# A change to a kernel

A Trainium2 kernel in raw Bass. Each change is traced through the code before it is run; then its result is given, and at the end why.

## The inputs

From the reference program:

~~~python
kernel_name = 'mk_macaron_d4_jaxref_r8_2a4abe'
~~~

The reference program's inputs, by name, type and shape:

~~~text
L0_attn_w: float32 [16, 256, 128]
L0_attn_Wq: float32 [128, 128]
L0_attn_Wk: float32 [128, 128]
L0_attn_Wv: float32 [128, 128]
L0_attn_Wr: float32 [128, 128]
L0_attn_u_bias: float32 [16, 8]
L0_attn_v_bias: float32 [16, 8]
L0_ffn_bn_gamma: float32 [128]
L0_ffn_bn_beta: float32 [128]
L0_ffn_w_q: float32 [2048, 128]
L0_ffn_keys_p: float32 [8, 32, 2, 128]
L0_ffn_down: float32 [8192, 128]
L0_ffn_up: float32 [8192, 128]
L1_attn_W_qkv: float32 [384, 128]
L1_attn_W_o: float32 [128, 128]
L1_ffn_wqkv: float32 [2, 128, 1536]
L1_ffn_q_scale: float32 [2, 64]
L1_ffn_k_scale: float32 [2, 64]
L1_ffn_wo: float32 [2, 512, 128]
L1_ffn_ln_g: float32 [2, 128]
L1_ffn_ln_b: float32 [2, 128]
L1_ffn_w1: float32 [2, 128, 682]
L1_ffn_b1: float32 [2, 682]
L1_ffn_w2: float32 [2, 341, 128]
L1_ffn_b2: float32 [2, 128]
L2_attn_W_q: float32 [128, 128]
L2_attn_W_k: float32 [128, 128]
L2_attn_W_v: float32 [128, 128]
L2_attn_b_q: float32 [128]
L2_attn_b_k: float32 [128]
L2_attn_b_v: float32 [128]
L2_ffn_router_w: float32 [128, 64]
L2_ffn_gate_w: float32 [64, 128, 64]
L2_ffn_up_w: float32 [64, 128, 64]
L2_ffn_down_w: float32 [64, 64, 128]
L2_ffn_shared_gate_w: float32 [128, 64]
L2_ffn_shared_up_w: float32 [128, 64]
L2_ffn_shared_down_w: float32 [64, 128]
L3_attn_latent_queries: float32 [1, 64, 16, 8]
L3_attn_W_k: float32 [128, 128]
L3_attn_W_v: float32 [128, 128]
L3_attn_W_g: float32 [1024, 128]
L3_attn_W_p: float32 [128, 128]
L3_ffn_w_gate: int32 [384, 128]
L3_ffn_w_up: int32 [384, 128]
L3_ffn_w_down: int32 [128, 384]
~~~

## The kernel

This version passes the check below. Parts that the changes do not touch are left out, as marked.

~~~python
from contextlib import ExitStack
import numpy as np
import concourse.bass as bass
from concourse import mybir
F32 = mybir.dt.float32
I32 = mybir.dt.int32
U32 = mybir.dt.uint32
ALU = mybir.AluOpType
ACT = mybir.ActivationFunctionType
AX = mybir.AxisListType.X
ds = bass.ds
P = 128
D = 128
NB = 16
L = 256
# ... lines 16 to 99 left out
        loaded = [ph.sem(f"loaded{q}") for q in range(4)]
# ... lines 101 to 167 left out
            loaded, zeroed, shifted, scaled = (ph.sem(n) for n in ("loaded", "zeroed", "shifted", "scaled"))
# ... lines 169 to 229 left out
def full_attention(nc, tag, R, XN, A, W, ident):
    scale = D ** -0.5
    with Phase(nc, tag) as ph:
        xs = ph.sb("xs", [P, L])
# ... lines 234 to 244 left out
        names = ("loaded cleared staged projected v_made v_copied qk_ready scored shifted exped summed shared turned "
                 "turned_copied valued trip_done passed").split()
        sm = {n: ph.sem(n) for n in names}
        with nc.Block() as block:
# ... lines 249 to 255 left out
            def _(pool):
                pool.memset(zeros[:, :], 0.0).then_inc(sm["cleared"], 1)
            @block.tensor
            def _(pe):
                pe.wait_ge(sm["loaded"], 64)
                with pe.Fori(0, NB) as b:
                    pe.wait_ge(sm["trip_done"], b + 1)
                    pe.wait_ge(sm["staged"], b + 1)
                    pe.matmul(PJ[:, 0:L], wq[:, :], xs[:, :], start=True, stop=True)
                    pe.matmul(PJ[:, L:2 * L], wk[:, :], xs[:, :], start=True, stop=True).then_inc(sm["projected"], 1)
                    for t in range(2):
                        o = pe.matmul(VP[:, t * P:(t + 1) * P], xs[:, t * P:(t + 1) * P], wv[:, :], start=True, stop=True)
                    o.then_inc(sm["v_made"], 1)
# ... lines 269 to 277 left out
                    for t in range(2):
# ... lines 279 to 281 left out
                        o.then_inc(sm["valued"], 1)
            @block.scalar
            def _(act):
                act.wait_ge(sm["loaded"], 64)
                with act.Fori(0, NB) as b:
# ... lines 287 to 290 left out
                    act.wait_ge(sm["v_made"], b + 1)
# ... lines 292 to 301 left out
            def _(dve):
                dve.sem_inc(sm["trip_done"], 1)
                dve.wait_ge(sm["loaded"], 64)
                dve.wait_ge(sm["cleared"], 1)
                with dve.Fori(0, NB) as b:
                    seq = ds(b * L, L)
                    dve.wait_ge(sm["trip_done"], b + 1)
                    dve.tensor_copy(xs[:, :], XN[:, seq]).then_inc(sm["staged"], 1)
                    for t in range(2):
                        dve.wait_ge(sm["scored"], 2 * b + t + 1)
                        dve.sem_inc(sm["passed"], 1)
# ... lines 313 to 319 left out
                    dve.wait_ge(sm["valued"], 2 * b + 2)
                    at = R[:, seq].rearrange("p (t q) -> p t q", t=2)
# ... lines 322 to 324 left out
def strip_attention(nc, tag, kind, R, XN, A, W, ident, shifted=None):
    rel = kind == "rel"
    NH, HD, G, WIN = 16, 8, 8, 384
# ... lines 328 to 334 left out
    with Phase(nc, tag) as ph:
        xs = ph.sb("xs", [P, L])
# ... lines 337 to 365 left out
        names = ("loaded cleared prepared staged projected prepped crossed parts_made split spread_qk spread_v strips_qk "
                 "strips_v x_made x_kept scored shifted exped turned et_copied valued ot_kept backed recips normed o_turned o_copied "
                 "final added v_made v_copied rp_made rp_kept rp_split rp_spread rp_ready passed").split()
        sm = {n: ph.sem(n) for n in names}
# ... lines 370 to 387 left out
        with nc.Block() as block:
            @block.sync
            def _(sp):
# ... lines 391 to 404 left out
                def held(sem, value):
                    until(sp, sem, value)
                    sp.sem_inc(sm["passed"], 1)
# ... lines 408 to 429 left out
            def _(pool):
                pool.tensor_copy(xs[:, :], XN[:, 0:L]).then_inc(sm["staged"], 1)
                pool.memset(strips[:, :, :, L:L + 2], 0.0).then_inc(sm["cleared"], 1)
                pool.memset(V[:, :, :, :, :], 0.0).then_inc(sm["cleared"], 1)
                pool.wait_ge(sm["cleared"], 2)
                pool.memset(V[:, :, :, :, HD:HD + 1], 1.0).then_inc(sm["cleared"], 1)
# ... lines 436 to 441 left out
                def stage(n):
                    if not isinstance(n, int) or n > 0:
                        pool.wait_ge(sm["v_made"], n)
                        pool.sem_inc(sm["passed"], 1)
                    pool.tensor_copy(xs[:, :], XN[:, ds(n * L, L)]).then_inc(sm["staged"], 1)
                def in_parts(done, whole_, rests, parts, before):
                    for n in range(3):
                        if n > 0:
                            pool.wait_ge(done, before + 2 * n)
                            pool.sem_inc(sm["passed"], 1)
# ... lines 452 to 456 left out
                def split(n, par):
                    if not rel:
                        pool.wait_ge(sm["parts_made"], 2 * n + 2)
                        pool.tensor_tensor(whole[:, :, :], cross[:, 0, :, :], cross[:, 1, :, :], ALU.add).then_inc(sm["prepped"], 1)
                    pool.wait_ge(sm["prepped"], n + 1)
                    if not isinstance(n, int) or n > 1:
                        pool.wait_ge(sm["spread_qk"], G * (n - 1))
                        if rel:
                            pool.wait_ge(sm["spread_v"], G * (n - 1))
                    pool.sem_inc(sm["passed"], 1)
                    in_parts(sm["split"], whole[:, :, :], (rest1[:, :, :], rest2[:, :, :]),
                             [part[:, par, k, :, :] for k in range(3)], 5 * n)
                split(0, 0)
                stage(1)
                split(1, 1)
                with pool.Fori(0, NB // 2 - 1) as i:
                    for s in range(2):
                        stage(2 * i + s + 2)
                        split(2 * i + s + 2, s)
            @block.tensor
            def _(pe):
# ... lines 478 to 486 left out
                def distance_rows(b, j, t):
# ... lines 488 to 494 left out
                    for at, first, n, row in ((0, 2 * L - own, own, t * P), (own, 0, WIN - own, t * P + 1)):
                        for h in range(2):
                            rows = slice(64 * h, 64 * h + 64)
                            o = pe.matmul(XP[:, h, at:at + n], strips[rows, g, 2, row:row + P], RP[rows, g, first:first + n],
# ... lines 499 to 521 left out
                def spread_out(b, j, which):
# ... lines 523 to 525 left out
                    if which == "qk":
                        until(pe, sm["strips_v" if rel else "strips_qk"], p)
                        until(pe, sm["split"], 5 * n + 5)
# ... lines 529 to 539 left out
                def values(b, j):
# ... lines 541 to 548 left out
                    for c in range(2):
                        first = 0 if rel or c == 0 else P
                        for h in range(4):
                            i = blocks.index((first // P, c))
                            o = pe.matmul(OT[32 * h:32 * h + 32, g // 2 % 2, first:L], V[:, j // G % 2, c, 2 * g - 2 + h, :],
                                          ET[:, j // 2 % 2, h, i:i + 2 - first // P, :], start=c == 0, stop=c == 1)
                    o.then_inc(sm["valued"], 1)
# ... lines 556 to 559 left out
                def project(n, left, right):
                    pe.matmul(EX[:, 0:L], left[:, :], xs[:, :], start=True, stop=True)
                    return pe.matmul(EX[:, L:2 * L], right[:, :], xs[:, :], start=True, stop=True)
                def make_values(n):
                    for t in range(2):
                        o = pe.matmul(EX[:, t * P:(t + 1) * P], xs[:, t * P:(t + 1) * P], wv[:, :], start=True, stop=True)
                    o.then_inc(sm["v_made"], 1)
# ... lines 567 to 570 left out
                def extras(b, j):
                    g, n = j % G, 2 * b + j // G
                    if g == 7 and inside(b, n + 2):
                        until(pe, sm["staged"], n + 3)
# ... lines 575 to 586 left out
                    if g == 4 and inside(b, n - 1):
                        until(pe, sm["normed"], 2 * n)
                        turn_out(n - 1).then_inc(sm["final" if rel else "o_turned"], 1)
                    if g == 5 and inside(b, n - 1) and not rel:
                        until(pe, sm["o_copied"], n)
                        pe.matmul(EX[:, 0:L], wo[:, :], oT[:, :], start=True, stop=True).then_inc(sm["final"], 1)
                    if g == 6 and inside(b, n + 1):
                        until(pe, sm["prepped" if rel else "parts_made"], n + 2 if rel else 2 * n + 4)
                        until(pe, sm["added"], n + 1)
# ... lines 596 to 616 left out
                pe.wait_ge(sm["staged"], 1)
# ... lines 618 to 625 left out
                pe.wait_ge(sm["cleared"], 3)
# ... lines 627 to 630 left out
            def _(act):
# ... lines 632 to 642 left out
                def keep_out(b, n, half):
                    if inside(b, n):
                        until(act, sm["valued"], 4 * n + 2 * half + 2)
# ... lines 646 to 661 left out
                def step(b, j):
# ... lines 663 to 675 left out
                    if g == 7 and inside(b, n + 1):
                        until(act, sm["v_made"], n + 2)
                        until(act, sm["valued"], 4 * n + 2)
# ... lines 679 to 686 left out
            def _(dve):
                dve.sem_inc(sm["added"], 1)
# ... lines 689 to 707 left out
                def shift(b, j, h):
# ... lines 709 to 714 left out
                    for t in range(2):
# ... lines 716 to 718 left out
                        dve.sem_inc(sm["passed"], 1)
                        dve.tensor_tensor_reduce(S[:, j % 2, h, t, 0:keys(t)], SC[:, h, t, 0:keys(t)], add, -scale, 3e38,
                                                 ALU.add, ALU.min, least[:, j % 2, h, t:t + 1]).then_inc(sm["shifted"], 1)
                def keep_turned(b, j, h):
                    if exists(b, j):
                        p = 16 * b + j
                        until(dve, sm["turned"], 2 * p + h + 1)
                        until(dve, sm["valued"], 8 * b + j // 2 - 1)
# ... lines 727 to 731 left out
                def keep_out(b, n, half):
                    if inside(b, n):
                        until(dve, sm["valued"], 4 * n + 2 * half + 2)
                        until(dve, sm["backed"], 2 * n)
                        dve.tensor_copy(OTs[:, 2 * half:2 * half + 2, :], OT[:, :, :]).then_inc(sm["ot_kept"], 1)
                def normalize(n, t):
                    rows = EX[:, :].rearrange("p (h c) -> p h c", h=NH)
                    until(dve, sm["backed"], 2 * n + t + 1)
                    until(dve, sm["final"], n)
                    dve.reciprocal(rec[:, t, :], rows[:, :, HD]).then_inc(sm["recips"], 1)
                    dve.wait_ge(sm["recips"], 2 * n + t + 1)
                    share = rec[:, t, :].rearrange("p (h o) -> p h o", o=1).broadcast_to([P, NH, HD])
                    dve.tensor_tensor(O[:, t, :, :], rows[:, :, 0:HD], share, ALU.mult).then_inc(sm["normed"], 1)
                def prepare(n):
                    until(dve, sm["projected"], n + 1)
                    until(dve, sm["split"], 5 * n)
# ... lines 748 to 756 left out
                def residual(n):
                    until(dve, sm["final"], n + 1)
                    dve.tensor_tensor(R[:, ds(n * L, L)], EX[:, 0:L], R[:, ds(n * L, L)], ALU.add).then_inc(sm["added"], 1)
# ... lines 760 to 787 left out
                    rotate(0, 0)
                    rotate(0, 1)
                steps(dve, step)
def window_attention(nc, tag, R, A, W, ident):
    NH, HD, VW = 8, 64, 512
    BF = mybir.dt.bfloat16
    with Phase(nc, tag) as ph:
        xs = ph.sb("xs", [P, 2, L])
        wq, wk, wv = (ph.sb(n, [P, VW]) for n in ("wq", "wk", "wv"))
        wo = ph.sb("wo", [P, 4, D])
        tab = ph.sb("tab", [P, 2, 2, 2, HD])
        qs = ph.sb("qs", [P, 2, 2, HD])
        band = ph.sb("band", [P, 2, L])
        identb = ph.sb("identb", [P, P], BF)
        mask0, mask1 = ph.sb("mask0", [P, 4, P], BF), ph.sb("mask1", [P, 2, 192], BF)
        back = ph.sb("back", [P, 1])
        sq, m1, m2 = (ph.sb(n, [P, 2, NH, HD]) for n in ("sq", "m1", "m2"))
        ssum, clipped, log, inv, near, fine = (ph.sb(n, [P, 2, 2 * NH]) for n in ("ssum", "clipped", "log", "inv", "near", "fine"))
        qk = ph.sb("qk", [P, 2, 2, NH, HD])
        QKT = ph.sb("QKT", [P, 2, 4, L])
        E0, E1 = ph.sb("E0", [P, NH, P]), ph.sb("E1", [P, NH, L])
        nmax, total, rec = (ph.sb(n, [P, 16]) for n in ("nmax", "total", "rec"))
        ETa, ETb = ph.sb("ETa", [P, 4, P]), ph.sb("ETb", [P, 4, P])
        V = ph.sb("V", [P, 2, 2, NH, HD])
        oT = ph.sb("oT", [P, 2, 4, L])
# ... lines 813 to 819 stand in the diff
        flat = (lambda ap: ap.rearrange("p w (h c) -> p w h c", c=HD))
        def first(n):
            return isinstance(n, int) and n == 0
        def last_one(n):
            return isinstance(n, int) and n == LAST
        def use(n, k):
            if last_one(n) and k > 2:
                k -= 1
            return 1 + 5 * n + k
        def used(n):
            return 2 if first(n) else 1 + 5 * n
        def sequences(engine, body):
            body(0, 0)
            with engine.Fori(0, (NB - 2) // 2) as i:
                for odd in range(2):
                    body(2 * i + 1 + odd, 1 - odd)
            body(LAST, LAST % 2)
        with nc.Block() as block:
            @block.sync
            def _(sp):
                load(sp, wq[:, :], W["q"], sm["loaded"])
                load(sp, wk[:, :], W["k"], sm["loaded"])
                load(sp, wv[:, :], W["v"], sm["loaded"])
                load(sp, wo[:, :, :], W["o"], sm["loaded"])
# ... lines 844 to 849 stand in the diff
                pool.memset(E1[:, :, :], 0.0).then_inc(sm["cleared"], 1)
                pool.memset(back[:, :], 10.0 * float(np.log(2.0))).then_inc(sm["back_set"], 1)
                pool.tensor_copy(identb[:, :], ident[:, :]).then_inc(sm["tables"], 1)
                pool.wait_ge(sm["loaded"], loads)
                pool.wait_ge(sm["cleared"], 2)
                for g in range(4):
                    pool.tensor_copy(mask0[:, g, :], band[:, 0, 0:P]).then_inc(sm["tables"], 1)
                for g in range(2):
# ... lines 858 to 866 stand in the diff
                        pool.wait_ge(sm["turned0"], turned)
                    pool.tensor_tensor(qk[:, t, :, :, :], m1[:, :, :, :], m2[:, :, :, :], ALU.add).then_inc(sm["rotated"], 1)
                def scale(n, t):
                    pool.wait_ge(sm["rotated"], 2 * n + t + 1)
                    pool.wait_ge(sm["refined"], 2 * n + t + 1)
                    one = qk[:, t, :, :, :].rearrange("p w h c -> p (w h) c")
                    share = fine[:, t, :].rearrange("p (h o) -> p h o", o=1).broadcast_to([P, 2 * NH, HD])
                    pool.tensor_tensor(one, one, share, ALU.mult).then_inc(sm["qk_ready"], 1)
                def weigh(n, u):
                    pool.wait_ge(sm["recips"], 3 * n + u + 1)
                    heads = slice(0, 8) if u == 0 else slice(4 + 4 * u, 8 + 4 * u)
                    E = E0[:, :, :] if u == 0 else E1[:, 4 * (u - 1):4 * u, 64:L]
                    n_heads, w = (8, P) if u == 0 else (4, 192)
# ... lines 880 to 901 stand in the diff
                        rotate(n + 1, 1, used(n))
                    weigh(n, 1)
                    if not last_one(n):
                        scale(n + 1, 1)
                        rotate(n + 2, 0, use(n, 2) + 1)
                    weigh(n, 2)
                sequences(pool, sequence)
            @block.tensor
            def _(pe):
                pe.wait_ge(sm["loaded"], loads)
                pe.wait_ge(sm["tables"], 9)
# ... lines 913 to 919 stand in the diff
                    pe.wait_ge(sm["squared"], 2 * n + 3)
                    for t in range(2):
                        last = pe.matmul(PJ[:, t, :], xs[:, par, t * P:(t + 1) * P], wv[:, :], start=True, stop=True)
                    last.then_inc(sm["v_made"], 1)
                def score(n, u):
                    if not (first(n) and u == 0):
                        pe.wait_ge(sm["exped"], 3 * n + u)
                    t, heads, w = (0, 4, P) if u == 0 else (1, 2, 192)
                    base = 0 if u < 2 else 2
                    for b in range(2):
                        m = mask0[:, :, :] if u == 0 else mask1[:, :, :]
                        pe.matmul(S[:, b, 0:heads * w], identb[:, :], m, start=True, stop=False, skip_group_check=True)
                    for g in range(heads):
                        for b in range(2):
                            rows = slice(64 * b, 64 * b + 64)
                            last = pe.matmul(S[:, b, g * w:(g + 1) * w], QKT[rows, 0, base + g, t * P:(t + 1) * P],
                                             QKT[rows, 1, base + g, t * 64:t * 64 + w], start=False, stop=True,
                                             skip_group_check=True)
                    last.then_inc(sm["scored"], 1)
                def turn(bank, at, blocks):
                    if not (isinstance(at, int) and at == 0):
                        pe.wait_ge(sm[f"copied{bank}"], at)
                    for i, block_ in enumerate(blocks):
                        last = pe.transpose(TU[:, bank, i * P:(i + 1) * P], block_, ident[:, :])
                    last.then_inc(sm[f"turned{bank}"], 1)
                def turn_unit(n, u, at):
                    pe.wait_ge(sm["weighed"], 3 * n + u + 1)
# ... lines 947 to 956 left out
                def output(n, par):
                    pe.wait_ge(sm["kept0"], n + 1)
                    pe.wait_ge(sm["kept1"], n + 1)
                    for g in range(4):
                        last = pe.matmul(OV[:, 1, 0:L], wo[:, g, :], oT[:, par, g, :], start=g == 0, stop=g == 3)
                    last.then_inc(sm["final"], 1)
                def attend(n, par, u, at):
                    pe.wait_ge(sm["v_copied"], n + 1)
                    if u == 0 and not first(n):
                        pe.wait_ge(sm["kept0"], n)
                    if u == 1 and not first(n):
                        pe.wait_ge(sm["added"], n)
                    for k in range(2):
                        pe.wait_ge(sm[f"copied{k}"], at + 1)
                    for g in range(4 if u == 0 else 2):
                        pair = g if u == 0 else 2 * (u - 1) + g
                        for c in range(1 if u == 0 else 2):
                            for k in range(2):
                                ET = (ETa, ETb)[k]
                                last = pe.matmul(OV[64 * k:64 * k + 64, min(u, 1), pair * P:(pair + 1) * P],
                                                 V[:, par, c, 2 * pair + k, :], ET[:, g if u == 0 else 2 * g + c, :],
                                                 start=c == 0, stop=u == 0 or c == 1)
                    last.then_inc(sm["valued"], 1)
                project(0, 0, 0)
                pe.wait_ge(sm["squared"], 1)
                project(0, 0, 1)
                pe.wait_ge(sm["squared"], 2)
# ... lines 984 to 986 left out
                pe.wait_ge(sm["copied1"], 1)
# ... lines 988 to 990 left out
                def sequence(n, par):
                    pe.wait_ge(sm["copied0"], used(n))
                    pe.wait_ge(sm["copied1"], used(n))
                    score(n, 1)
                    if not first(n):
                        turn_unit(n - 1, 2, use(n, 0))
                    if not last_one(n):
                        pe.wait_ge(sm["v_copied"], n + 1)
                        project(n + 1, 1 - par, 1)
                    if not first(n):
                        attend(n - 1, 1 - par, 2, use(n, 0))
                    score(n, 2)
                    turn_unit(n, 0, use(n, 1))
                    if not last_one(n):
                        turn_qk(n + 1, 0, use(n, 2))
                        pe.wait_ge(sm["squared"], 2 * n + 4)
                        project(n + 2, par, 0)
                    attend(n, par, 0, use(n, 1))
                    if not last_one(n):
                        pe.wait_ge(sm["copied0"], use(n, 2) + 1)
                        pe.wait_ge(sm["copied1"], use(n, 2) + 1)
                        score(n + 1, 0)
                    turn_unit(n, 1, use(n, 3))
                    if not first(n):
                        output(n - 1, 1 - par)
                    if not last_one(n):
                        values(n + 1, 1 - par)
                        turn_qk(n + 1, 1, use(n, 4))
                    attend(n, par, 1, use(n, 3))
                sequences(pe, sequence)
# ... lines 1021 to 1024 left out
            def _(act):
                act.preload_act_table_set("natural_log_exp_and_others")
                act.wait_ge(sm["back_set"], 1)
                def square(n, t):
                    act.wait_ge(sm["m_made"], 2 * n + t + 1)
                    if not (first(n) and t == 0):
                        act.wait_ge(sm["ssummed"], 2 * n + t)
                    act.activation(sq[:, :, :, :], flat(PJ[:, :, :]), ACT.Square).then_inc(sm["squared"], 1)
                def invert(n, t):
                    act.wait_ge(sm["clipped"], 2 * n + t + 1)
                    act.activation(log[:, t, :], clipped[:, t, :], ACT.Ln, scale=2.0 ** 20).then_inc(sm["logged"], 1)
                    act.wait_ge(sm["logged"], 2 * n + t + 1)
                    if not first(n):
                        act.wait_ge(sm["refined"], 2 * n + t - 1)
                    act.activation(inv[:, t, :], log[:, t, :], ACT.Exp, scale=-0.5, bias=back[:, 0:1]).then_inc(sm["inverted"], 1)
# ... lines 1040 to 1054 left out
                def copy_values(n, par):
                    act.wait_ge(sm["v_made"], n + 1)
                    act.activation(V[:, par, :, :, 0:HD], flat(PJ[:, :, :]), ACT.Copy).then_inc(sm["v_copied"], 1)
                def half(w, t):
                    return QKT[:, w, :, t * P:(t + 1) * P]
                act.wait_ge(sm["cleared"], 2)
# ... lines 1061 to 1070 left out
                def keep_first(n, par):
                    act.wait_ge(sm["valued"], 3 * n + 1)
                    act.activation(oT[:, par, :, 0:P], OV[:, 0, :].rearrange("p (g c) -> p g c", g=4), ACT.Copy).then_inc(sm["kept0"], 1)
                def sequence(n, par):
                    if not first(n):
                        copy(0, use(n, 0), ETa[:, :, :])
                    exponentials(n, 1)
                    if not last_one(n):
                        square(n + 1, 1)
                    copy(0, use(n, 1), ETa[:, :, :])
                    exponentials(n, 2)
                    if not last_one(n):
                        invert(n + 1, 1)
                        copy(1, use(n, 2), half(0, 0))
                        copy(0, use(n, 2), half(1, 0))
                        square(n + 2, 0)
                    copy(0, use(n, 3), ETa[:, :, :])
                    keep_first(n, par)
                    if not last_one(n):
                        exponentials(n + 1, 0)
                        copy(0, use(n, 4), half(1, 1))
                        copy_values(n + 1, 1 - par)
                        invert(n + 2, 0)
                sequences(act, sequence)
                copy(0, use(LAST, 4), ETa[:, :, :])
            @block.vector
            def _(dve):
                dve.wait_ge(sm["tables"], 9)
                def multiply(n, t):
                    dve.wait_ge(sm["qk_made"], 2 * n + t + 1)
                    if not (first(n) and t == 0):
                        dve.wait_ge(sm["rotated"], 2 * n + t)
# ... lines 1103 to 1107 left out
                    dve.tensor_tensor(m2[:, :, :, 32:HD], src[:, :, :, 0:32], table(1, 32, HD), ALU.mult).then_inc(sm["m_made"], 1)
                def sum_squares(n, t):
                    dve.wait_ge(sm["squared"], 2 * n + t + 1)
                    dve.tensor_reduce(ssum[:, t, :], sq[:, :, :, :].rearrange("p w h c -> p (w h) c"), AX, ALU.add).then_inc(sm["ssummed"], 1)
                    dve.wait_ge(sm["ssummed"], 2 * n + t + 1)
                    if not first(n):
                        dve.wait_ge(sm["refined"], 2 * n + t - 1)
                    dve.tensor_scalar(clipped[:, t, :], ssum[:, t, :], 1e-24, None, ALU.max).then_inc(sm["clipped"], 1)
                def refine(n, t):
                    dve.wait_ge(sm["inverted"], 2 * n + t + 1)
                    dve.tensor_tensor(near[:, t, :], inv[:, t, :], inv[:, t, :], ALU.mult).then_inc(sm["doubled"], 1)
                    dve.wait_ge(sm["doubled"], 2 * n + t + 1)
                    dve.scalar_tensor_tensor(near[:, t, :], near[:, t, :], -0.5, clipped[:, t, :], ALU.mult, ALU.mult).then_inc(sm["halved"], 1)
                    dve.wait_ge(sm["halved"], 2 * n + t + 1)
                    if not first(n):
# ... lines 1123 to 1131 left out
                def copy(at, dst):
                    dve.wait_ge(sm["turned1"], at + 1)
                    dve.tensor_copy(dst, TU[:, 1, :].rearrange("p (i c) -> p i c", i=4)).then_inc(sm["copied1"], 1)
                def invert(n, u):
                    dve.wait_ge(sm["exped"], 3 * n + u + 1)
                    heads = slice(0, 8) if u == 0 else slice(4 + 4 * u, 8 + 4 * u)
                    dve.reciprocal(rec[:, heads], total[:, heads]).then_inc(sm["recips"], 1)
                def keep_second(n, par):
                    dve.wait_ge(sm["valued"], 3 * n + 3)
                    dve.tensor_copy(oT[:, par, :, P:L], OV[:, 1, :].rearrange("p (g c) -> p g c", g=4)).then_inc(sm["kept1"], 1)
                def residual(n):
                    dve.wait_ge(sm["final"], n + 1)
                    at = R[:, ds(n * L, L)]
                    dve.tensor_tensor(at, OV[:, 1, 0:L], at, ALU.add).then_inc(sm["added"], 1)
# ... lines 1146 to 1158 left out
                def sequence(n, par):
                    largest(n, 1)
                    invert(n, 0)
                    if not first(n):
                        copy(use(n, 0), ETb[:, :, :])
                    if not last_one(n):
                        refine(n + 1, 0)
                        multiply(n + 1, 1)
                    largest(n, 2)
                    invert(n, 1)
                    copy(use(n, 1), ETb[:, :, :])
                    if not first(n):
                        keep_second(n - 1, 1 - par)
                    if not last_one(n):
                        sum_squares(n + 1, 1)
                        refine(n + 1, 1)
                        multiply(n + 2, 0)
                    if not last_one(n):
                        largest(n + 1, 0)
                    invert(n, 2)
                    copy(use(n, 3), ETb[:, :, :])
                    if not first(n):
                        residual(n - 1)
                    if not last_one(n):
                        sum_squares(n + 2, 0)
                        copy(use(n, 4), queries(1))
                sequences(dve, sequence)
# ... lines 1186 to 1188 left out
def gated_ffn(nc, tag, kind, R, XN, W):
# ... lines 1190 to 1194 left out
    with Phase(nc, tag) as ph:
# ... lines 1196 to 1200 left out
        names = "loaded weights_ready gate_made up_made gated hidden out_made trip_done".split()
        sm = {n: ph.sem(n) for n in names}
# ... lines 1203 to 1208 left out
        with nc.Block() as block:
# ... lines 1210 to 1225 left out
            def _(pe):
# ... lines 1227 to 1229 left out
                with pe.Fori(0, NBLK // U) as g:
# ... lines 1231 to 1237 left out
                    for k in range(U * NC):
                        s, c = k // NC, k % NC
                        x = XN[:, ds((U * g + s) * BLK, BLK)]
# ... lines 1241 to 1265 left out
            def _(dve):
                dve.sem_inc(sm["trip_done"], 1)
# ... lines 1268 to 1272 left out
                with dve.Fori(0, NBLK // U) as g:
                    def residual(s):
                        dve.wait_ge(sm["out_made"], U * g + s + 1)
                        at = ds((U * g + s) * BLK, BLK)
                        if gelu:
                            o = dve.scalar_tensor_tensor(R[:, at], OUT[:, s, :], b2[:, 0:1], R[:, at], ALU.add, ALU.add)
                        else:
                            o = dve.scalar_tensor_tensor(R[:, at], OUT[:, s, :], 0.5, R[:, at], ALU.mult, ALU.add)
# ... lines 1281 to 1301 left out
def latent_attention(nc, tag, X, XN, A, W, ident):
    scale = 8 ** -0.5
    NP_ = 8
    with Phase(nc, tag) as ph:
        xs, xopen = ph.sb("xs", [P, L]), ph.sb("xopen", [P, 2, 64])
# ... lines 1307 to 1323 left out
        names = ("loaded cleared staged k_made v_made parts_made k_ready v_copied scored s1_made smaxed s2_made s_exped "
                 "ssummed sinverted probs p_turned p_copied att_made att_ready g_made gmaxed g1_made g_exped gsummed "
                 "ginverted gates g_turned g_copied weighted w_copied final added").split()
        sm = {n: ph.sem(n) for n in names}
# ... lines 1328 to 1331 left out
        with nc.Block() as block:
            @block.sync
            def _(sp):
# ... lines 1335 to 1339 left out
                sp.wait_ge(sm["cleared"], 1)
# ... lines 1341 to 1343 left out
            def _(pool):
                pool.memset(lat[:, :, :], 0.0).then_inc(sm["cleared"], 1)
# ... lines 1346 to 1355 left out
            def _(pe):
                pe.wait_ge(sm["loaded"], loads)
                def open_sequence(n):
                    pe.wait_ge(sm["staged"], 2 * n + 2)
                    if not isinstance(n, int):
                        pe.wait_ge(sm["added"], n)
                        pe.wait_ge(sm["g1_made"], 4 * n)
                    pe.matmul(PJ[:, 0:L], wk[:, :], xs[:, :], start=True, stop=True)
                    pe.matmul(PJ[:, L:2 * L], wkx[:, :], xs[:, :], start=True, stop=True).then_inc(sm["k_made"], 1)
                    pe.matmul(PV[:, 0:P], xopen[:, :, :], wv[:, :], start=True,
                              stop=True).then_inc(sm["v_made"], 1)
                    for q in range(2):
                        pe.matmul(GA[:, q, :], xs[:, 0:P], wg[:, q * 512:(q + 1) * 512], start=True, stop=True).then_inc(sm["g_made"], 1)
                def scores(n):
# ... lines 1370 to 1377 left out
                    for q in range(2):
                        pe.wait_ge(sm["g1_made"], 4 * n + q + 1)
                        pe.matmul(GA[:, q, :], xs[:, P:L], wg[:, q * 512:(q + 1) * 512], start=True, stop=True).then_inc(sm["g_made"], 1)
                open_sequence(0)
                scores(0)
                with pe.Fori(0, NB) as b:
# ... lines 1384 to 1415 left out
                    pe.matmul(PJ[:, 0:L], wp[:, :], wt[:, :], start=True, stop=True).then_inc(sm["final"], 1)
            @block.scalar
            def _(act):
                def copy_values(n):
                    act.wait_ge(sm["v_made"], n + 1)
# ... lines 1421 to 1448 left out
            def _(dve):
                dve.sem_inc(sm["added"], 1)
                dve.wait_ge(sm["loaded"], loads)
                def stage(q):
                    if not isinstance(q, int):
                        dve.wait_ge(sm["g_made"], 4 * q)
                    dve.tensor_copy(xs[:, :], XN[:, ds(q * L, L)]).then_inc(sm["staged"], 1)
                    for n in range(2):
                        o = dve.tensor_copy(xopen[:, n, :], XN[:, ds(q * L + n * P, 64)])
                    o.then_inc(sm["staged"], 1)
# ... lines 1459 to 1483 left out
                stage(0)
                first_half(0)
                with dve.Fori(0, NB) as b:
                    stage(b + 1)
                    dve.wait_ge(sm["s_exped"], b + 1)
                    dve.tensor_reduce(ssum[:, :], pr[:, :, :], AX, ALU.add).then_inc(sm["ssummed"], 1)
                    dve.wait_ge(sm["ssummed"], b + 1)
# ... lines 1491 to 1503 left out
                    dve.wait_ge(sm["final"], b + 1)
                    at = ds(b * L, L)
                    dve.tensor_tensor(X[:, at], PJ[:, 0:L], X[:, at], ALU.add).then_inc(sm["added"], 1)
def product_key_experts(nc, tag, X, XN, A, W, ident, eps):
    NH, NK, E = 8, 32, 1024
    U = 2
    RING, SG_RING, W_RING = 8, 2, 4
    with Phase(nc, tag) as ph:
# ... lines 1512 to 1531 left out
        names = ("loaded stats moments sds invs scales negs affine fused_made fused_ready normed sim_made sim_copied "
                 "tops cands bests summed sigm weighed w_turned h_made h_on mixed out_made added passed").split()
        sm = {n: ph.sem(n) for n in names}
        loads = 16 * 6
        with nc.Block() as block:
# ... lines 1537 to 1549 left out
            def _(pool):
                def tile(t, s):
                    pool.wait_ge(sm["sim_copied"], t + 1)
                    for h in range(NH):
                        pool.wait_ge(sm["weighed"], NH * t + h + 1)
# ... lines 1555 to 1559 left out
            def _(pe):
# ... lines 1561 to 1568 left out
                def hidden(t):
                    for n in range(8):
                        if n == 4:
                            pe.wait_ge(sm["sim_copied"], t + 1)
                        o = pe.matmul(HT[:, n // 4, n % 4 * P:(n % 4 + 1) * P], down[:, n * P:(n + 1) * P], XN[:, ds(t * P, P)],
# ... lines 1574 to 1576 left out
                def tile(t, s):
# ... lines 1578 to 1580 left out
                    for h in range(NH):
                        if h == 4:
                            pe.wait_ge(sm["added"], t + 1)
                            hidden(t + 1)
                        pe.wait_ge(sm["weighed"], NH * t + h + 1 + RING)
# ... lines 1586 to 1599 left out
            def _(act):
# ... lines 1601 to 1605 left out
                def normed(t):
                    act.activation(xb[:, :], XN[:, ds(t * P, P)], ACT.Identity, bias=col[:, 3:4],
# ... lines 1608 to 1617 left out
                def tile(t, s):
                    for h in range(NH):
# ... lines 1620 to 1624 left out
                        act.wait_ge(sm["weighed"], NH * t + h + 1 + RING - SG_RING)
# ... lines 1626 to 1633 left out
            def _(dve):
                dve.sem_inc(sm["weighed"], RING)
                dve.sem_inc(sm["w_turned"], W_RING)
                dve.sem_inc(sm["mixed"], 2)
                dve.sem_inc(sm["added"], 1)
# ... lines 1639 to 1651 left out
                def best_of_sides(tile, slot):
                    dve.wait_ge(sm["sim_copied"], tile + 1)
                    dve.sem_inc(sm["passed"], 1)
# ... lines 1655 to 1657 left out
                def best_pairs(tile, slot):
# ... lines 1659 to 1663 left out
                    dve.sem_inc(sm["passed"], 1)
# ... lines 1665 to 1667 left out
                def tile(t, s):
                    dve.wait_ge(sm["bests"], t + 1)
                    for h in range(NH):
                        dve.wait_ge(sm["sigm"], NH * t + h + 1)
                        dve.wait_ge(sm["w_turned"], NH * t + h + 1)
                        dve.scalar_tensor_tensor(w[:, h % W_RING, :], S[:, h, :], best[:, s, h, 7:8], SG[:, h % SG_RING, :],
                                                 ALU.is_ge, ALU.mult).then_inc(sm["weighed"], 1)
# ... lines 1675 to 1682 left out
                    at = ds(t * P, P)
                    dve.scalar_tensor_tensor(X[:, at], OUT, 0.5, X[:, at], ALU.mult, ALU.add).then_inc(sm["added"], 1)
# ... lines 1685 to 1700 left out
def route(nc, tag, XN, A, W, ident, rows_dram, place, vals):
    with Phase(nc, tag) as ph:
# ... lines 1703 to 1705 left out
        xs = ph.sb("xs", [P, U, P])
# ... lines 1707 to 1711 left out
        before = ph.sb("before", [P, 2, NE])
        LR, CN = ph.ps("LR", [P, U, 512]), ph.ps("CN", [P, U, 512])
        names = ("loaded staged rows_made rows_copied rows_out scored gmaxed gtopped gopened masks topped lefted "
                 "selected tsums tclips tinvs wsels walls vals_made counted before_made poss places zeroed trip_done passed").split()
        sm = {n: ph.sem(n) for n in names}
        with nc.Block() as block:
            @block.sync
            def _(sp):
                for dst, src in ((wr, W["router"]), (tri, A["tri"]), (ones, A["ones"]), (token, A["token"])):
                    load(sp, dst[:, :], src, sm["loaded"])
                sp.sem_inc(sm["rows_out"], 16)
                with sp.Fori(0, NT // U) as g:
                    for s in range(U):
                        sp.wait_ge(sm["rows_copied"], U * g + s + 1)
                        sp.dma_start(rows_dram[ds((U * g + s) * P, P), :], rows[:, s, :]).then_inc(sm["rows_out"], 16)
                sp.wait_ge(sm["rows_out"], 16 * NT + 16)
            @block.tensor
            def _(pe):
                pe.wait_ge(sm["loaded"], 64)
                pe.wait_ge(sm["zeroed"], 1)
                with pe.Fori(0, NT // U) as g:
                    pe.wait_ge(sm["trip_done"], g + 1)
                    for s in range(U):
                        pe.wait_ge(sm["staged"], U * g + s + 1)
                        pe.matmul(LR[:, s, 0:NE], xs[:, s, :], wr[:, :], start=True, stop=True)
                        pe.transpose(LR[:, s, P:2 * P], xs[:, s, :], ident[:, :]).then_inc(sm["rows_made"], 1)
# ... lines 1738 to 1743 left out
            def _(act):
                with act.Fori(0, NT // U) as g:
                    act.wait_ge(sm["trip_done"], g + 1)
                    act.wait_ge(sm["rows_out"], 16 * U * g + 16)
                    for s in range(U):
                        act.activation(xs[:, s, :], XN[:, ds((U * g + s) * P, P)], ACT.Copy).then_inc(sm["staged"], 1)
# ... lines 1750 to 1755 left out
            def _(dve):
                dve.sem_inc(sm["trip_done"], 1)
                dve.sem_inc(sm["before_made"], 1)
# ... lines 1759 to 1761 left out
                with dve.Fori(0, NT // U) as g:
# ... lines 1763 to 1768 left out
                    for s in range(U):
                        dve.wait_ge(sm["gmaxed"], at(s))
                        dve.sem_inc(sm["passed"], 1)
# ... lines 1772 to 1780 left out
                    for s in range(U):
                        dve.wait_ge(sm["masks"], at(s))
                        dve.sem_inc(sm["passed"], 1)
                        dve.max(top[:, s, :], masked[:, s, :]).then_inc(sm["topped"], 1)
                    for s in range(U):
                        dve.wait_ge(sm["topped"], at(s))
                        dve.sem_inc(sm["passed"], 1)
# ... lines 1788 to 1801 left out
                    for s in range(U):
                        dve.wait_ge(sm["tinvs"], at(s))
                        dve.wait_ge(sm["wsels"], at(s))
                        one = vals[:, ds(U * g + s, 1), :, :].rearrange("p o n c -> p (o n) c")
                        dve.tensor_scalar(one[:, :, 1:3], wsel[:, s, :].rearrange("p (n e) -> p n e", e=2), tinv[:, s:s + 1],
                                          2.5, ALU.mult, ALU.mult).then_inc(sm["walls"], 1)
                        dve.tensor_copy(one[:, :, 0], token[:, ds(U * g + s, 1)].broadcast_to([P, NE // 2])).then_inc(sm["vals_made"], 1)
# ... lines 1809 to 1813 left out
                    for s in range(U):
                        dve.wait_ge(sm["poss"], at(s))
                        o = dve.tensor_tensor(place[:, ds(U * g + s, 1), :].rearrange("p o e -> p (o e)"), pos[:, s, :],
                                              sel[:, s, :], ALU.mult)
                    o.then_inc(sm["trip_done"], 1)
def find_slots(nc, tag, A, place, vals, info):
# ... lines 1820 to 1823 left out
    with Phase(nc, tag) as ph:
        slot1 = ph.sb("slot1", [P, GE, 64])
        R = 6
        hot = ph.sb("hot", [P, R, GE * CAP], BF)
# ... lines 1828 to 1832 left out
        names = "loaded slots zeroed split hots used summed first_sum trip_done".split()
        sm = {n: ph.sem(n) for n in names}
# ... lines 1835 to 1837 left out
        with nc.Block() as block:
# ... lines 1839 to 1844 left out
            def _(dve):
                dve.sem_inc(sm["trip_done"], 1)
                dve.tensor_copy(p9[:, :, 0:3], v3).then_inc(sm["split"], 1)
                dve.wait_ge(sm["split"], 1)
                dve.tensor_tensor(r1, v3, p9[:, :, 0:3], ALU.subtract).then_inc(sm["split"], 1)
                dve.wait_ge(sm["split"], 2)
                dve.tensor_copy(p9[:, :, 3:6], r1).then_inc(sm["split"], 1)
                dve.wait_ge(sm["split"], 3)
                dve.tensor_tensor(r2, r1, p9[:, :, 3:6], ALU.subtract).then_inc(sm["split"], 1)
                dve.wait_ge(sm["split"], 4)
                dve.tensor_copy(p9[:, :, 6:9], r2).then_inc(sm["split"], 1)
                dve.wait_ge(sm["slots"], 1)
                with dve.Fori(0, NE // GE) as g:
                    for n in range(NT):
                        if n >= R:
                            dve.wait_ge(sm["used"], NT * g + n - R + 1)
                        else:
                            dve.wait_ge(sm["trip_done"], g + 1)
                        a = place[:, n, ds(g * GE, GE)].rearrange("p (e o) -> p e o", o=1).broadcast_to([P, GE, CAP])
                        dve.tensor_tensor(hot[:, n % R, :].rearrange("p (e c) -> p e c", e=GE), a, slot1[:, :, :],
# ... lines 1865 to 1871 left out
                    dve.tensor_tensor(info[:, ds(g * NPG, NPG), :], tot[:, :, 0, :], pair_sum[:, :, :],
                                      ALU.add).then_inc(sm["trip_done"], 1)
            @block.tensor
            def _(pe):
                pe.wait_ge(sm["zeroed"], 1)
                pe.wait_ge(sm["split"], 5)
                with pe.Fori(0, NE // GE) as g:
                    pe.wait_ge(sm["trip_done"], g + 1)
                    pe.matmul(IN[:, 0, 0:9 * NPG], zero[:, :], zero[:, 0:9 * NPG], start=True, stop=True, skip_group_check=True)
                    for n in range(NT):
                        pe.wait_ge(sm["hots"], NT * g + n + 1)
                        for q in range(NPG):
                            o = pe.matmul(IN[:, 0, 9 * q:9 * q + 9], hot[:, n % R, q * P:(q + 1) * P],
                                          part[:, n, ds(g * NPG + q, 1), :].rearrange("p o c -> p (o c)"),
# ... lines 1886 to 1890 left out
def run_experts(nc, tag, A, W, ident, rows_dram, info, Eout):
    U = 4
    NPAIR = NE // 2
    with Phase(nc, tag) as ph:
# ... lines 1895 to 1901 left out
        names = ("loaded toks wss own_in idxs turned copied gu_made gated ups hids outs trip_done passed".split()
                 + [f"{what}{s}" for what in ("gathered", "weights") for s in range(U)])
        sm = {n: ph.sem(n) for n in names}
# ... lines 1905 to 1907 left out
        with nc.Block() as block:
            @block.sync
            def _(sp):
                load(sp, own[:, :], A["block64"], sm["own_in"])
                with sp.Fori(0, NPAIR // U) as g:
                    sp.wait_ge(sm["trip_done"], g + 1)
                    for s in range(U):
                        n = U * g + s
                        w = sm[f"weights{s}"]
                        load(sp, wgt[:, s, :, :], gate_w[ds(n, 1)].rearrange("o h e i -> h (o e) i"), w)
                        load(sp, wut[:, s, :, :], up_w[ds(n, 1)].rearrange("o h e i -> h (o e) i"), w)
                        load(sp, wdt[:, s, :], down_w[ds(n, 1)].rearrange("o p h -> (o p) h"), w)
            @block.gpsimd
            def _(pool):
                with pool.Fori(0, NPAIR // U) as g:
                    pool.wait_ge(sm["trip_done"], g + 1)
                    for s in range(U):
                        pool.wait_ge(sm["idxs"], U * g + s + 1)
                        pool.sem_inc(sm["passed"], 1)
# ... lines 1927 to 1956 left out
            def _(dve):
                dve.sem_inc(sm["trip_done"], 1)
# ... lines 1959 to 1964 left out
                with dve.Fori(0, NPAIR // U) as g:
                    dve.wait_ge(sm["trip_done"], g + 1)
                    for s in range(U):
                        dve.tensor_copy(idx[:, s:s + 1], tok[:, ds(U * g + s, 1)]).then_inc(sm["idxs"], 1)
# ... lines 1969 to 1974 left out
                    for s in range(U):
                        dve.wait_ge(sm["outs"], U * g + s + 1)
                        o = dve.tensor_scalar(Eout[:, ds(U * g + s, 1), :].rearrange("p o c -> p (o c)"), IO[:, s, P:2 * P],
                                              ws[:, ds(U * g + s, 1)], None, ALU.mult)
                    o.then_inc(sm["trip_done"], 1)
def combine(nc, tag, X, XN, W, info, Eout):
# ... lines 1981 to 1984 left out
    with Phase(nc, tag) as ph:
        lane = ph.sb("lane", [P, T])
        R = 4
        hot = ph.sb("hot", [P, R, BLK], BF)
# ... lines 1989 to 1993 left out
        names = ("loaded counted g_made u_made gated hids hots used out_made trip_done "
                 "part0 part1 part2 rest1 rest2").split()
        sm = {n: ph.sem(n) for n in names}
        def chunk(ap, c):
            return ap[:, c * CH:(c + 1) * CH, :].rearrange("p n c -> p (n c)")
        with nc.Block() as block:
# ... lines 2000 to 2016 left out
            def _(pe):
                pe.wait_ge(sm["loaded"], 48)
                with pe.Fori(0, NBLK) as g:
                    x = XN[:, ds(g * BLK, BLK)]
# ... lines 2021 to 2023 left out
                    for n in range(NPAIR):
# ... lines 2025 to 2027 left out
                        for k in range(3):
                            o = pe.matmul(OUT[:, :], part[:, k, n, :], hot[:, n % R, :], start=n == 0 and k == 0, stop=False)
# ... lines 2030 to 2048 left out
            def _(dve):
                dve.sem_inc(sm["trip_done"], 1)
                dve.wait_ge(sm["counted"], 1)
                with dve.Fori(0, NBLK) as g:
                    at = ds(g * BLK, BLK)
                    for n in range(NPAIR):
                        if n >= R:
                            dve.wait_ge(sm["used"], NPAIR * g + n - R + 1)
                        else:
                            dve.wait_ge(sm["trip_done"], g + 1)
                        dve.tensor_scalar(hot[:, n % R, :], lane[:, at], info[:, n, 0:1], None, ALU.is_equal).then_inc(sm["hots"], 1)
# ... lines 2060 to 2076 left out
            loaded = ph.sem("loaded")
# ... lines 2078 to 2134 left out
def laid_out(inputs):
# ... lines 2136 to 2148 left out
    q, k, v = np.split(w["L1_attn_W_qkv"], 3, axis=0)
# ... lines 2150 to 2152 left out
    q, k, v = np.split(w["L1_ffn_wqkv"], 3, axis=2)
# ... lines 2154 to 2184 left out
~~~

## The check

Each version is built for the chip and then run in the instruction-level simulator with its race detector on. The run must end, and the outputs must be finite and agree with the reference within bounds. A version can fail by a data race, a semaphore race, a deadlock, NaN or inf, wrong values, a read of memory that it has not written, or a refusal by the build. The simulator fills memory that was never written with NaN and refuses most reads of bytes that still belong to an earlier tile.

## Change 1, to the kernel above

~~~diff
--- before.py
+++ after.py
@@ -813,7 +813,7 @@
         PJ, S, TU, OV = (ph.ps(n, [P, 2, 512]) for n in ("PJ", "S", "TU", "OV"))
         names = ("loaded cleared tables back_set staged qk_made v_made squared m_made ssummed clipped logged inverted "
                  "doubled halved refined rotated qk_ready v_copied scored maxed exped turned0 turned1 copied0 "
-                 "copied1 valued recips weighed kept0 kept1 final added").split()
+                 "copied1 valued recips weighed kept0 kept1 final added passed").split()
         sm = {n: ph.sem(n) for n in names}
         loads = 16 * 7
         LAST = NB - 1
@@ -844,6 +844,18 @@
                 load(sp, tab[:, :, :, :, :], A["xpos_rows"], sm["loaded"])
                 load(sp, qs[:, :, :, :], W["qk_scale_rows"], sm["loaded"])
                 load(sp, band[:, :, :], A["band"], sm["loaded"])
+                def stage(n, par):
+                    sp.dma_start(xs[0:64, par, :], R[0:64, ds(n * L, L)]).then_inc(sm["staged"], 16)
+                    sp.dma_start(xs[64:P, par, 1:L], R[64:P, ds(n * L, L - 1)]).then_inc(sm["staged"], 16)
+                def sequence(n, par):
+                    if not last_one(n):
+                        sp.wait_ge(sm["v_made"], n + 1)
+                        sp.sem_inc(sm["passed"], 1)
+                        stage(n + 2, par)
+                sp.wait_ge(sm["cleared"], 2)
+                stage(0, 0)
+                stage(1, 1)
+                sequences(sp, sequence)
             @block.gpsimd
             def _(pool):
                 pool.memset(xs[:, :, :], 0.0).then_inc(sm["cleared"], 1)
@@ -858,9 +870,6 @@
                     pool.tensor_copy(mask1[:, g, :], band[:, 1, 64:L]).then_inc(sm["tables"], 1)
                 for t in range(2):
                     pool.tensor_tensor(tab[:, t, :, :, :], tab[:, t, :, :, :], qs[:, :, :, :], ALU.mult).then_inc(sm["tables"], 1)
-                def stage(n, par):
-                    pool.tensor_copy(xs[0:64, par, :], R[0:64, ds(n * L, L)]).then_inc(sm["staged"], 1)
-                    pool.tensor_copy(xs[64:P, par, 1:L], R[64:P, ds(n * L, L - 1)]).then_inc(sm["staged"], 1)
                 def rotate(n, t, turned):
                     pool.wait_ge(sm["m_made"], 2 * n + t + 1)
                     if not first(n):
@@ -880,22 +889,12 @@
                     share = rec[:, heads].rearrange("p (h o) -> p h o", o=1).broadcast_to([P, n_heads, w])
                     pool.tensor_tensor(E, E, share, ALU.mult).then_inc(sm["weighed"], 1)
                 pool.wait_ge(sm["tables"], 9)
-                stage(0, 0)
-                stage(1, 1)
-                pool.wait_ge(sm["staged"], 4)
                 rotate(0, 0, 0)
                 scale(0, 0)
                 rotate(0, 1, 0)
                 scale(0, 1)
                 rotate(1, 0, 1)
                 def sequence(n, par):
-                    if not last_one(n):
-                        pool.wait_ge(sm["v_made"], n + 1)
-                        pool.wait_ge(sm["rotated"], 2 * n + 3)
-                        if not first(n):
-                            pool.wait_ge(sm["weighed"], 3 * n)
-                        stage(n + 2, par)
-                        pool.wait_ge(sm["staged"], 2 * n + 6)
                     weigh(n, 0)
                     if not last_one(n):
                         scale(n + 1, 0)
@@ -913,7 +912,7 @@
                 pe.wait_ge(sm["cleared"], 2)
                 def project(n, par, t):
                     x = xs[:, par, t * P:(t + 1) * P]
-                    pe.wait_ge(sm["staged"], 2 * n + 2)
+                    pe.wait_ge(sm["staged"], 32 * n + 32)
                     pe.matmul(PJ[:, 0, :], x, wq[:, :], start=True, stop=True)
                     pe.matmul(PJ[:, 1, :], x, wk[:, :], start=True, stop=True).then_inc(sm["qk_made"], 1)
                 def values(n, par):
~~~

### Trace

**Step 1. The diff, hunk by hunk.**
- Names: a semaphore `passed` is added to the window phase.
- `sync` block: gains `stage`, a `sequence` body, a wait on `cleared` and two prologue stages. It writes `xs`, reads `R`, and raises `staged` by 16 per DMA and `passed` by 1.
- `gpsimd`, definition: the old `stage`, two `tensor_copy` with +1 each, is removed.
- `gpsimd`, body: the prologue stages and `wait_ge(staged, 4)` go. So does the per-sequence block with its waits on `v_made`, `rotated`, `weighed` and `staged`.
- `tensor`: the wait in `project` becomes `32 * n + 32`, from `2 * n + 2`.

**Step 2. New name and operands.** `sm` is built from `names`, so `sm["passed"]` exists, and nothing printed in this phase waits on it. The printed list rises from 36 names to 37, far from 256. The DMAs are SBUF to SBUF, fp32 on both sides, with no cast and no PSUM. Their shapes match: [64, 256] to [64, 256], and [64, 255] to [64, 255]. The destination `xs[64:P, par, 1:L]` starts at an element boundary. Partitions are dim 0 on both sides. These operands are legal for the sync queue.

**Step 3. Does the memset of `xs` come before the DMA writes?** `pool.memset(xs[:, :, :], 0.0)` and the `E1` memset each raise `cleared` by 1. The sync engine has `sp.wait_ge(sm["cleared"], 2)` before `stage(0, 0)`. Both increments are needed for 2, so the zero in column 0 of partitions 64 to 127 is placed and the DMAs land after it. This closes.

**Step 4. The prologue, with numbers.** Sync issues four DMAs with no wait between them:
- A: `xs[0:64, 0, :]`, `staged` +16
- B: `xs[64:P, 0, 1:L]`, `staged` +16
- C: `xs[0:64, 1, :]`, `staged` +16
- D: `xs[64:P, 1, 1:L]`, `staged` +16

The total is 64. PE then runs `project(0, 0, 0)`, which waits `staged >= 32*0 + 32 = 32` and reads `xs[:, 0, 0:128]`, the bytes of A and B.

Question: does 32 prove that A and B landed? Four DMAs can be in flight on one semaphore, and any increments summing to 32 meet the wait: A and B, A and C, C and D, or parts of all four.

The Trainium skill's page on DMA says completion is not FIFO per issuing engine. It warns that two DMAs in flight on one semaphore can let a wait pass on the later one's early engine completions, and asks for one semaphore per in-flight slot. On HWDGE, a DMA using fewer than 16 engines also has its remaining count posted immediately. These 64-partition copies are likely to use all 16, but each engine's +1 is still independent.

Could another wait keep C and D from issuing before A and B are done? On sync, `stage(1, 1)` follows `stage(0, 0)` directly. On PE, the printed waits before the project are `loaded`, `tables >= 9` and `cleared >= 2`; none concerns `xs` staging. The `tables` wait delays PE in time but proves no order with the DMAs. The suspicion stands: the wait for 32 can be met by different increments, and the matmul's read of slot 0 is then unordered with A or B.

**Step 5. What the old code had here.** The old `stage` ran on one compute queue, with increments following its four copies, so `staged >= 2` named the first two. `pool.wait_ge(sm["staged"], 4)` only held the pool. The scaled count 32 keeps the arithmetic but loses that producer order.

**Step 6. Steady state: can `stage(n + 2)` overlap `stage(n + 1)`?** Sync waits `v_made >= n + 1` first.

At n = 0 it needs `values(0)`. That function waits `squared >= 3`, meaning `square(1, 0)`, which rests on `project(1, 1, 0)` and its wait `staged >= 64`. The calls themselves are in lines left out, but the `squared` wait is printed. At 64 all four prologue DMAs are complete, so only the two of `stage(2, 0)` are then in flight, and `project(2, 0, 0)` waits for 96, the whole total.

At n = 7, `v_made >= 8` needs `values(7)`, issued in PE's sequence 6 after `project(8, ...)`, whose wait is 288. All of stages 0 to 8 are done; `stage(9)` brings the total to 320, exactly what `project(9, ...)` asks.

At n = 14, `stage(16)` brings it to 544, and `project(16, 0, 0)` waits 544. At n = 15 nothing is staged. The trouble is confined to the prologue.

**Step 7. Overwriting a slot.** `stage(n + 2, par)` writes the slot that `values(n)` reads. `v_made` is raised by the last of its matmuls, and matmuls complete in program order, so the earlier projections of n are finished too. This write-after-read closes.

**Step 8. Reads of `R`.** `residual(n - 1)` in DVE's sequence n writes columns `(n-1)*L` onward, while sync reads block n + 2 or a later one sync has reached. Sync can run no further ahead than `v_made` allows, and every block is staged before its own residual because `final` depends on its projection. Block 16 reads columns 4096 to 4351; the old code read the same columns, and the width of `R` is in omitted lines, so it is left unjudged.

**Step 9. Waits removed from the pool.**
- `rotated >= 2n + 3`: `scale(n + 1, 0)` carries the same wait, `2(n+1) + 0 + 1`.
- `v_made`: moved to sync.
- `weighed >= 3n`: the next pool operation is `weigh(n, 0)`, on `E0`, while `weigh(n-1, 2)` wrote `E1`. PE still waits on `weighed` for its own reads.
- `staged`: the pool no longer reads or writes `xs` after the memset.

No fault shows. The last sequence has no stage in either version.

**Step 10. Deadlock?** Sync needs only `cleared` and `v_made`; PE needs `staged`. At trip 0, PE reaches `values(0)` on `staged` 64, which the prologue supplies alone. No cycle appears.

**Step 11. Weighing.** The one fault is PE's first wait, `staged >= 32`, with 64 pending from four unordered DMAs. It is a structural ambiguity in which increments satisfy a wait. The unordered read of `xs[:, 0, :]` is its consequence. The ambiguous wait comes before the matmul it guards, so the forecast is a semaphore race. A data-race report on the same spot is the nearest alternative, and a pass is possible only if the detector treats one queue's DMAs as completing in order.

Verdict before the run: it fails with a semaphore race (chance of passing: 10 in 100).

### Result

The version failed with a semaphore race.

~~~text
SemaphoreRace: PE (I-7451) waits for semaphore $104 l1a_att0_staged >= 32, which can be met by SP (I-7239) (incremented it to 16), SP (I-7240) (incremented it to 32) and also by SP (I-7241) (incremented it to 48), SP (I-7242) (incremented it to 64): on hardware the wait may pass after either.
~~~

## Trying a fix

Steps 4 and 11 of the trace found this fault. PE I-7451 is the wait for `staged >= 32`; SP I-7239 and I-7240 are `stage(0, 0)`, and SP I-7241 and I-7242 are `stage(1, 1)`. A repair must order the second pair after the first pair's full 32, on SP, where both are issued.

~~~diff
--- before.py
+++ after.py
@@ -855,4 +855,5 @@
                 sp.wait_ge(sm["cleared"], 2)
                 stage(0, 0)
+                sp.wait_ge(sm["staged"], 32)
                 stage(1, 1)
                 sequences(sp, sequence)
~~~

SP now issues the DMAs of `stage(1, 1)` only after A and B have raised `staged` to 32, so their increments come after those that PE counted. SP's wait needs nothing from PE, so no cycle forms. Later stages follow `v_made`, which rests on the preceding stage's full total. The remaining risk is a second fault that this one hid, such as a pool order lost with the removed waits or something in a left-out line. Chance of passing: 85 in 100.

The patched version passed the check.

The run confirms that one SP wait removes the ambiguity, and no second fault shows in the simulator; the version was not run on a chip. The patch cures the fault and gives up only the overlap of the two prologue stages. The word "must" in the try is too strict: issuing the second pair after PE's wait for 32, or giving each slot its own semaphore, would also remove the ambiguity. "Later stages follow `v_made`, which rests on the preceding stage's full total" rests, for `stage(2)`, on a first call of `project(1, ...)` in left-out lines.

## Why change 1 failed

The deciding rule is on the DMA page of the Trainium skill: completion is not FIFO per issuing engine, so a count short of the total of the DMAs in flight together on one semaphore does not tell which of them landed. Before the change the copies ran on the pool's compute queue, whose increments followed the copies. A chip would be at risk too: the skill page reports stale reads on trn2 from this pattern. No run here shows wrong values from this version.

The trace in hindsight. The forecast was right, and for the true cause. Step 4 decided it.

Step 2 is false in its count: "The printed list rises from 36 names to 37". The list has 33 names and becomes 34; the conclusion about 256 is unaffected.

The other numbers recount correctly: 96, 288, 320 and 544 in step 6, and columns 4096 to 4351 in step 8.

Step 6 leaned on calls in left-out lines, and step 8 left the width of `R` open. The patched version keeps the same `R` reads and the later staging order and passed, which supports both in the simulator. It also leaves out the pool waits that step 9 lists as removed, so its pass supports that step as well.

To carry over. When copies on a compute engine become DMAs with two slots prefetched on one counter, check for every wait that each increment it does not count is ordered after the wait or after all the increments it counts, or give each slot its own semaphore. Where neither order holds, the count does not say which slot landed.
